# A change to a kernel

A Trainium2 kernel in raw Bass. Each change is traced through the code before it is run; then its result is given, and at the end why.

## The inputs

From the reference program:

~~~python
kernel_name = 'mk_sandwich_d1_jaxref_r8_6673c6'
_drawn_inputs = setup_inputs
def setup_inputs(seed: int=0):
    np.random.seed(seed)
    _w = jnp.asarray
    def _L0_attn_setup():
        import jax, jax.numpy as jnp
        import numpy as np
        N_FILTERS = 128
        N_HEADS = 16
        key = jax.random.key(seed)
        k1, k2, k3 = jax.random.split(key, 3)
        x = jax.random.normal(k1, (8, 128, N_FILTERS), dtype=jnp.float32)
        w_qkv = jax.random.normal(k2, (N_FILTERS, N_FILTERS * 3), dtype=jnp.float32) * (0.02 / N_FILTERS) ** 0.5
        w_out = jax.random.normal(k3, (N_FILTERS, N_FILTERS), dtype=jnp.float32) * (0.02 / N_FILTERS) ** 0.5
        return {'x': x, 'w_qkv': w_qkv, 'w_out': w_out}
    _L0_attn_in = _L0_attn_setup()
    def _L0_ffn_setup():
        import jax, jax.numpy as jnp
        import numpy as np
        B, S, D = (2, 128, 128)
        E, K, F, FS = (8, 2, 64, 128)
        key = jax.random.key(seed)
        ks = jax.random.split(key, 9)
        s = lambda k, shape, fan: jax.random.normal(k, shape, jnp.float32) * fan ** (-0.5)
        return {'x': jax.random.normal(ks[0], (B, S, D), jnp.float32), 'Wr': s(ks[1], (D, E), D), 'Wg': s(ks[2], (E, D, F), D), 'Wu': s(ks[3], (E, D, F), D), 'Wd': s(ks[4], (E, F, D), F), 'Sg': s(ks[5], (D, FS), D), 'Su': s(ks[6], (D, FS), D), 'Sd': s(ks[7], (FS, D), FS), 'expert_bias': jnp.zeros((E,), jnp.float32)}
    _L0_ffn_in = _L0_ffn_setup()
    _d = {'L0_attn_x': _L0_attn_in['x'], 'L0_attn_w_qkv': _L0_attn_in['w_qkv'], 'L0_attn_w_out': _L0_attn_in['w_out'], 'L0_ffn_Wr': _L0_ffn_in['Wr'], 'L0_ffn_Wg': _L0_ffn_in['Wg'], 'L0_ffn_Wu': _L0_ffn_in['Wu'], 'L0_ffn_Wd': _L0_ffn_in['Wd'], 'L0_ffn_Sg': _L0_ffn_in['Sg'], 'L0_ffn_Su': _L0_ffn_in['Su'], 'L0_ffn_Sd': _L0_ffn_in['Sd'], 'L0_ffn_expert_bias': _L0_ffn_in['expert_bias']}
    _x0 = _d['L0_attn_x']
    _d['L0_attn_x'] = jax.random.normal(jax.random.fold_in(jax.random.key(seed), 1), (16, 256, 128), dtype=_x0.dtype)
    del _x0
    return _d
def setup_inputs(seed=0):
    import zlib
    import numpy as np
    out = dict(_drawn_inputs(seed))
    spreads = {'L0_ffn_expert_bias': (0.0, 0.1)}
    factors = {}
    for name, (base, spread) in spreads.items():
        noise = np.random.default_rng([zlib.crc32(name.encode()), seed]).standard_normal(out[name].shape)
        drawn = base * np.exp(spread * noise) if base else spread * noise
        out[name] = jnp.asarray(drawn.astype(out[name].dtype))
    for name, factor in factors.items():
        out[name] = (out[name] * factor).astype(out[name].dtype)
    return out
~~~

## The kernel

This version passes the check below. Parts that the changes do not touch are left out, as marked.

~~~python
from contextlib import ExitStack
import concourse.bass as bass
from concourse import mybir
F32 = mybir.dt.float32
BF16 = mybir.dt.bfloat16
U32 = mybir.dt.uint32
ALU = mybir.AluOpType
ACT = mybir.ActivationFunctionType
AX = mybir.AxisListType
P = 128
EPS = 1e-5
SLOTS = 16
RING = 3
DMA = 16
PARTS_Q = [(0, 3), (0, 2), (0, 1)]
PARTS_K = [(0, 3), (1, 2), (2, 1)]
ROWS = 48
# ... lines 18 to 44 stand in the diff
    NB, N, D = x.shape
    E, _, F = Wg.shape
    H = 16
    DH = D // H
    TT = N // P
    SCALE = float(D) ** -0.5
    STEPS = NB + LAST_LAG
    LOOP_FROM = LAST_LAG + 1
    LOOP_TO = LOOP_FROM + RING * ((NB - LOOP_FROM) // RING)
    assert D == P and N == 256 and 2 * F == P and E == 8 and H * DH == D and NB >= LOOP_TO
    with ExitStack() as ctx:
        def sb(name, shape, dt=F32):
            return ctx.enter_context(nc.sbuf_tensor(name, shape, dt))
        def psum(name, shape):
            return ctx.enter_context(nc.psum_tensor(name, shape, F32))
        def sem(name):
            return ctx.enter_context(nc.semaphore(name))
        wqkv_sb = sb("wqkv_sb", [P, 3 * D])
        wqk_sb = sb("wqk_sb", [P, 2, P])
        wout_sb = sb("wout_sb", [P, D])
        wr_sb = sb("wr_sb", [P, E])
        wg_sb = sb("wg_sb", [P, CHUNKS, P])
        wu_sb = sb("wu_sb", [P, CHUNKS, P])
        wd_sb = sb("wd_sb", [P, CHUNKS, D])
        bias_sb = sb("bias_sb", [P, TT, E])
        ident = sb("ident", [P, P])
        iota_i = sb("iota_i", [P, E], mybir.dt.int32)
        iota = sb("iota", [P, E])
        mhalf = sb("mhalf", [P, TT])
# ... lines 74 to 86 stand in the diff
        pv_sb = sb("pv_sb", [P, 2, N])
        oc = sb("oc", [P, N])
        den = sb("den", [P, N])
        rden = sb("rden", [P, N])
        on = sb("on", [P, N])
        st = {L: sb(f"st{L}", [P, TT, 6]) for L in (1, 2, 3, 4)}
        mv = {L: sb(f"mv{L}", [P, TT, 2]) for L in (1, 2, 3, 4)}
# ... lines 94 to 103 stand in the diff
        top_v = sb("top_v", [P, TT, 8])
        top_i = sb("top_i", [P, TT, 8], U32)
# ... lines 106 to 114 left out
        th = sb("th", [P, 2, N])
# ... lines 116 to 118 left out
        s1p = [psum(f"s1p{n}", [P, TT, N]) for n in range(2)]
        s2p = [psum(f"s2p{n}", [P, TT, N]) for n in range(2)]
        pvp = psum("pvp", [P, 512])
        bank_a = psum("bank_a", [P, 512])
        bank_d = [psum(f"bank_d{n}", [P, 512]) for n in range(2)]
        qk_dram = [nc.dram_tensor(f"qk_dram{r}", [6, 2, DH, 8, N], BF16).ap() for r in range(RING)]
        max_dram = nc.dram_tensor("max_dram", [3, H, N], BF16).ap()
        pv_dram = nc.dram_tensor("pv_dram", [2, P, N], F32).ap()
        rw_dram = nc.dram_tensor("rw_dram", [E, N], F32).ap()
        wqkv_load = sem("wqkv_load")
        w_load = sem("w_load")
# ... lines 130 to 132 left out
        qk_stacked = sem("qk_stacked")
        max_spilled = sem("max_spilled")
        max_stacked = sem("max_stacked")
        pv_spilled = sem("pv_spilled")
        pv_loaded = sem("pv_loaded")
        rw_spilled = sem("rw_spilled")
        rw_loaded = sem("rw_loaded")
# ... lines 140 to 148 left out
        xT_copied = sem("xT_copied")
        qk_done = sem("qk_done")
        part1_done = sem("part1_done")
        rest1_done = sem("rest1_done")
# ... lines 153 to 155 left out
        v_copied = sem("v_copied")
        s1_done = sem("s1_done")
        max_done = sem("max_done")
        maxT_done = sem("maxT_done")
        max1_done = sem("max1_done")
        max_rest_done = sem("max_rest_done")
# ... lines 162 to 165 left out
        pv_done = sem("pv_done")
        pv_copied = sem("pv_copied")
# ... lines 168 to 173 stand in the diff
        router_done = sem("router_done")
        logits_done = sem("logits_done")
# ... lines 176 to 186 left out
        wT_copied = sem("wT_copied")
        gu_done = sem("gu_done")
        tanh_done = sem("tanh_done")
        ha_done = sem("ha_done")
# ... lines 191 to 196 stand in the diff
        vareps_done = {L: sem(f"vareps{L}_done") for L in (1, 2, 3, 4)}
        rstd_done = {L: sem(f"rstd{L}_done") for L in (1, 2, 3, 4)}
        applied = {L: sem(f"applied{L}") for L in (1, 2, 3, 4)}
        block = ctx.enter_context(nc.Block())
        def count(per, b, k=0):
            if isinstance(b, int):
                return per * min(b, NB) + (k if b < NB else 0) if b >= 0 else 0
            return b * per + k if per != 1 else b + k
        def some(n):
            return not isinstance(n, int) or n > 0
        def steps(eng, slots):
            for i in range(LOOP_FROM):
                slots(i, i % RING)
            with eng.Fori(LOOP_FROM, LOOP_TO - RING + 1, RING) as i:
                for r in range(RING):
                    slots(i + r if r else i, (LOOP_FROM + r) % RING)
            for i in range(LOOP_TO, STEPS):
                slots(i, i % RING)
        def live(b):
            return not isinstance(b, int) or 0 <= b < NB
        def due(i, s, name):
            lag, slot = WHEN[name]
# ... lines 219 to 224 stand in the diff
            def load_weights():
                sp.dma_start(wr_sb[:], Wr).then_inc(w_load, DMA)
                sp.dma_start(wg_sb[:, 4, :], Sg).then_inc(w_load, DMA)
                sp.dma_start(wu_sb[:, 4, :], Su).then_inc(w_load, DMA)
                sp.dma_start(wd_sb[:, 4, :], Sd).then_inc(w_load, DMA)
                for e2 in range(2):
                    es = slice(4 * e2, 4 * e2 + 4)
                    half = slice(F * e2, F * e2 + F)
                    sp.dma_start(wg_sb[:, 0:4, half], Wg[es].rearrange("c d f -> d c f")).then_inc(w_load, DMA)
                    sp.dma_start(wu_sb[:, 0:4, half], Wu[es].rearrange("c d f -> d c f")).then_inc(w_load, DMA)
                    sp.dma_start(wd_sb[half, 0:4, :], Wd[es].rearrange("c f d -> f c d")).then_inc(w_load, DMA)
                for t in range(TT):
                    sp.dma_start(bias_sb[:, t, :], bias.rearrange("(a e) -> a e", a=1).broadcast_to([P, E])).then_inc(w_load, DMA)
                for gj in range(8):
                    for u in range(2):
                        sp.dma_start(wout_sb[16 * gj + 8 * u:16 * gj + 8 * u + 8, :],
                                     w_out[64 * u + 8 * gj:64 * u + 8 * gj + 8, :]).then_inc(w_load, DMA)
            def slots(i, r):
                for s in range(SLOTS):
                    if due(i, s, "load_x"):
                        b = i
                        if some(n_wait := count(TT, b)):
                            sp.wait_ge(applied[1], n_wait)
                        sp.dma_start(x_sb[:], x[b].rearrange("(t p) d -> p t d", p=P)).then_inc(x_load, DMA)
# ... lines 249 to 259 stand in the diff
                        for u in range(2):
# ... lines 261 to 271 stand in the diff
                        sp.wait_ge(max3_done, count(1, b, 1))
                        sp.dma_start(max_dram.rearrange("a h n -> h a n"), mparts[:]).then_inc(max_spilled, DMA)
                    if due(i, s, "max_stack"):
                        b = i - lag("max_stack")
                        sp.wait_ge(max_spilled, count(DMA, b, DMA))
                        q = qs[(r - lag("max_stack")) % RING]
                        for u in range(2):
                            sp.dma_start(q[64 * u + ROWS:64 * u + ROWS_MAX], max_dram[:, 8 * u:8 * u + 8, :]).then_inc(max_stacked, DMA)
                    for g in range(2):
                        if due(i, s, f"pv_spill{g}"):
                            b = i - lag(f"pv_spill{g}")
                            sp.wait_ge(pv_copied, count(2, b, g + 1))
                            sp.dma_start(pv_dram[g], pv_sb[:, g, :]).then_inc(pv_spilled, DMA)
                    if due(i, s, "pv_load"):
                        b = i - lag("pv_load")
                        sp.wait_ge(pv_spilled, count(2 * DMA, b, 2 * DMA))
                        rows = pv_dram.rearrange("g (j k) n -> (g j) k n", k=32)
                        sp.dma_start(oc[:], rows[:, 0:16, :]).then_inc(pv_loaded, DMA)
                        sp.dma_start(den[:], rows[:, 16:32, :]).then_inc(pv_loaded, DMA)
                    if due(i, s, "load_x2"):
                        b = i - lag("load_x2")
                        if some(n_wait := count(1, b)):
                            sp.wait_ge(add2_done, n_wait)
                        sp.dma_start(x_res[:], x[b].rearrange("(t p) d -> p t d", p=P)).then_inc(x_res_load, DMA)
                    if due(i, s, "w_spill"):
                        b = i - lag("w_spill")
                        sp.wait_ge(wT_copied, count(1, b, 1))
                        sp.dma_start(rw_dram, rwT[:]).then_inc(rw_spilled, DMA)
                    if due(i, s, "w_load"):
                        b = i - lag("w_load")
                        sp.wait_ge(rw_spilled, count(DMA, b, DMA))
                        for e2 in range(2):
                            src = rw_dram[4 * e2:4 * e2 + 4].rearrange("(a c) n -> a (c n)", a=1).broadcast_to([F, 4 * N])
                            sp.dma_start(rwb[F * e2:F * e2 + F].rearrange("p c n -> p (c n)"), src).then_inc(rw_loaded, DMA)
                    if due(i, s, "store"):
                        b = i - lag("store")
                        sp.wait_ge(add4_done, count(1, b, 1))
                        sp.dma_start(out[b].rearrange("(t p) d -> p t d", p=P), x4[:]).then_inc(stored, DMA)
            steps(sp, slots)
            sp.wait_ge(stored, DMA * NB)
        @block.tensor
        def _(pe):
            pe.wait_ge(consts, 3)
            pe.wait_ge(wqk_done, 2)
            def s1(b, r, k):
                h = head_of(k)
                row = 64 * (h // 8)
                if k == 0:
                    pe.wait_ge(qk_stacked, count(12 * DMA, b, 12 * DMA))
                    pe.wait_ge(ones_done, 1) if isinstance(b, int) and b == 0 else None
                if some(n_wait := count(H, b, k - 1)):
                    pe.wait_ge(max_done, n_wait)
                for c in range(TT):
                    mm = pe.matmul(s1p[k % 2][:, c, :], qs[r][row:row + ROWS, h % 8, c * P:(c + 1) * P],
                                   ks[r][row:row + ROWS, h % 8, :], start=True, stop=True)
                mm.then_inc(s1_done, 1)
            def s2(b, r, k):
                h = head_of(k)
                row = 64 * (h // 8)
                if k == 0:
                    pe.wait_ge(max_stacked, count(2 * DMA, b, 2 * DMA))
                if some(n_wait := count(H, b, k - 1)):
                    pe.wait_ge(exp_done, n_wait)
                for c in range(TT):
                    mm = pe.matmul(s2p[k % 2][:, c, :], ks[r][row:row + ROWS_MAX, h % 8, c * P:(c + 1) * P],
                                   qs[r][row:row + ROWS_MAX, h % 8, :], start=True, stop=True)
                mm.then_inc(s2_done, 1)
            def pv(b, r, g, n):
                u, c = n // TT, n % TT
                if n == 0:
                    pe.wait_ge(exp_done, count(H, b, 8 * g + 8))
                    pe.wait_ge(v_copied, count(1, b, 1))
                    if some(n_wait := count(2, b, g)):
                        pe.wait_ge(pv_copied, n_wait)
                for j in range(4):
                    k = 8 * g + 2 * j + u
                    mm = pe.matmul(pvp[32 * j:32 * j + 32, 0:N], va[r][:, c, k, :], pr[:, k, c * N:(c + 1) * N],
                                   start=(n == 0), stop=(n == 3))
                if n == 3:
                    mm.then_inc(pv_done, 1)
            def slots(i, r):
                for s in range(SLOTS):
                    if due(i, s, "maxT"):
# ... lines 355 to 395 stand in the diff
                    if due(i, s, "proj"):
                        b = i - lag("proj")
# ... lines 398 to 405 stand in the diff
                        mm.then_inc(proj_done, 1)
# ... lines 407 to 413 stand in the diff
                        mm.then_inc(x3T_done, 1)
# ... lines 415 to 422 stand in the diff
                        mm.then_inc(router_done, 1)
                    for n in range(CHUNKS):
                        if due(i, s, f"gu{n}"):
                            b = i - lag(f"gu{n}")
# ... lines 427 to 444 stand in the diff
                    if due(i, s, "down"):
# ... lines 446 to 452 stand in the diff
                                mm = pe.matmul(bank_d[0][:, c * P:(c + 1) * P], src, wd_sb[:, n, :],
                                               start=(n == 0), stop=(n == CHUNKS - 1))
                        mm.then_inc(down_done, 1)
            steps(pe, slots)
        @block.scalar
# ... lines 458 to 466 stand in the diff
                        nc.scalar.activation(pr[:, k, :], s2p[k % 2][:].rearrange("p c n -> p (c n)"),
                                             ACT.Exp, scale=SCALE).then_inc(exp_done, 1)
                    if due(i, s, "max1"):
                        b = i - lag("max1")
# ... lines 471 to 473 left out
                        nc.scalar.activation(mparts[:, 0, :], bank_a[0:H, 0:N], ACT.Copy, scale=-1.0).then_inc(max1_done, 1)
                    if due(i, s, "max2"):
                        b = i - lag("max2")
                        act.wait_ge(max_rest_done, count(1, b, 1))
                        if some(n_wait := count(DMA, b)):
                            act.wait_ge(max_spilled, n_wait)
# ... lines 480 to 488 stand in the diff
                            act.wait_ge(qk_spilled, n_wait)
                        nc.scalar.copy(parts[:, 0:2, :].rearrange("p a n -> p (a n)"), bank_a[:]).then_inc(part1_done, 1)
                    if due(i, s, "part2"):
# ... lines 492 to 502 stand in the diff
                        cp.then_inc(v_copied, 1)
                    for g in range(2):
                        if due(i, s, f"pv_copy{g}"):
                            b = i - lag(f"pv_copy{g}")
                            act.wait_ge(pv_done, count(2, b, g + 1))
# ... lines 508 to 513 stand in the diff
                        if some(n_wait := count(CHUNKS, b)):
                            act.wait_ge(gu_done, n_wait)
                        nc.scalar.copy(x3T[:], bank_d[1][:, 0:N]).then_inc(x3T_copied, 1)
                    for n in range(CHUNKS):
                        if due(i, s, f"tanh{n}"):
                            b = i - lag(f"tanh{n}")
# ... lines 520 to 526 stand in the diff
                        if some(n_wait := count(1, b)):
                            act.wait_ge(gp2_done, n_wait)
                        nc.scalar.activation(ge[:], gd[:], ACT.Exp).then_inc(gexp_done, 1)
                    if due(i, s, "wT_copy"):
                        b = i - lag("wT_copy")
# ... lines 532 to 534 left out
                        nc.scalar.copy(rwT[:], bank_a[0:E, 0:N]).then_inc(wT_copied, 1)
            steps(act, slots)
        @block.vector
        def _(dve):
            for r in range(RING):
# ... lines 540 to 542 left out
            for r in range(RING):
                nc.vector.memset(va[r][:], 0.0).then_inc(zeroed, 1)
            dve.wait_ge(zeroed, RING)
            for r in range(RING):
                dst = va[r][:].rearrange("p c (x u) k -> p (c x) (u k)", u=2)
# ... lines 548 to 551 left out
            for n in range(2):
                nc.vector.tensor_copy(wqk_sb[:, n, :].rearrange("p (u d x) -> p u d x", u=2, d=DH),
                                      wqkv_sb[:, n * D:(n + 1) * D].rearrange("p (u x d) -> p u d x", u=2, x=8)).then_inc(wqk_done, 1)
            dve.wait_ge(iota_i_done, 1)
            nc.vector.tensor_copy(iota[:], iota_i[:]).then_inc(consts, 1)
            def stats(L, b, tiles):
                if some(n_wait := count(TT, b)):
                    dve.wait_ge(aggr_done[L], n_wait)
                for t in range(TT):
                    nc.vector.bn_stats(st[L][:, t, :], tiles(t)).then_inc(stats_done[L], 1)
            def apply(L, b, dst, tiles):
                dve.wait_ge(rstd_done[L], count(1, b, 1))
# ... lines 564 to 571 stand in the diff
                        b = i - lag("max_rest")
# ... lines 573 to 575 left out
                        nc.vector.scalar_tensor_tensor(out=mrest[:], in0=bank_a[0:H, 0:N], scalar=-1.0, in1=mparts[:, 0, :],
                                                       op0=ALU.mult, op1=ALU.subtract).then_inc(max_rest_done, 1)
                    for L in (1, 2, 3, 4):
                        if due(i, s, f"aggr{L}"):
                            b = i - lag(f"aggr{L}")
# ... lines 581 to 593 stand in the diff
                                nc.vector.bn_aggr(mv[L][:, t, :], st[L][:, t, :]).then_inc(aggr_done[L], 1)
                    if due(i, s, "stats1"):
                        dve.wait_ge(x_load, count(DMA, i, DMA))
                        stats(1, i, lambda t: x_sb[:, t, :])
                    if due(i, s, "apply1"):
                        if some(n_wait := count(1, i)):
                            dve.wait_ge(xT_done, n_wait)
                        apply(1, i, xn, lambda t: x_sb[:, t, :])
                    if due(i, s, "rest1"):
# ... lines 603 to 606 left out
                        nc.vector.tensor_tensor(rest[:], bank_a[:], parts[:, 0:2, :].rearrange("p a n -> p (a n)"),
                                                ALU.subtract).then_inc(rest1_done, 1)
                    if due(i, s, "recip"):
                        b = i - lag("recip")
                        dve.wait_ge(pv_loaded, count(2 * DMA, b, 2 * DMA))
                        if some(n_wait := count(1, b)):
                            dve.wait_ge(norm_done, n_wait)
# ... lines 614 to 626 stand in the diff
                        dve.wait_ge(add2_done, count(1, b, 1))
                        stats(3, b, lambda t: x2b[:, t, :])
                    if due(i, s, "apply3"):
                        b = i - lag("apply3")
                        x2b = x2[(r - lag("apply3")) % RING]
                        if some(n_wait := count(1, b)):
                            dve.wait_ge(x3T_done, n_wait)
                        apply(3, b, x3, lambda t: x2b[:, t, :])
                    if due(i, s, "top"):
                        b = i - lag("top")
# ... lines 637 to 639 left out
                        nc.vector.tensor_tensor(lg[:].rearrange("p t e -> p (t e)"), bank_d[0][:, 0:TT * E],
                                                bias_sb[:].rearrange("p t e -> p (t e)"), ALU.add).then_inc(logits_done, 1)
                        dve.wait_ge(consts, 3)
                        dve.wait_ge(logits_done, count(1, b, 1))
# ... lines 644 to 679 left out
                                                        ALU.is_equal, ALU.mult).then_inc(wa_done, 1)
# ... lines 681 to 687 stand in the diff
                            nc.vector.scalar_tensor_tensor(out=ha[:, n % 2, :], in0=th[:, n % 2, :], scalar=1.0, in1=bank[:, 0:N],
                                                           op0=ALU.add, op1=ALU.mult).then_inc(ha_done, 1)
                            dve.wait_ge(ha_done, count(CHUNKS, b, n + 1))
                            if some(n_wait := count(1, b)):
                                dve.wait_ge(down_done, n_wait)
                            nc.vector.scalar_tensor_tensor(out=hb[:, ORDER[n], :], in0=ha[:, n % 2, :], scalar=0.5, in1=bank[:, N:2 * N],
# ... lines 694 to 706 stand in the diff
            nc.gpsimd.memset(ident[:], 0.0).then_inc(ident_zeroed, 1)
            pool.wait_ge(ident_zeroed, 1)
            nc.gpsimd.affine_select(out=ident[:], in_=ident[:], compare_op=ALU.not_equal, fill=1.0, base=0,
# ... lines 710 to 712 left out
            def rstd(L, b):
# ... lines 714 to 718 left out
                if some(n_wait := count(TT, b)):
                    pool.wait_ge(applied[L], n_wait)
# ... lines 721 to 723 left out
            def slots(i, r):
                for s in range(SLOTS):
# ... lines 726 to 741 left out
                    if due(i, s, "norm"):
                        b = i - lag("norm")
                        pool.wait_ge(recip_done, count(1, b, 1))
                        if some(n_wait := count(1, b)):
                            pool.wait_ge(proj_done, n_wait)
                        nc.gpsimd.tensor_tensor(on[:], oc[:], rden[:], ALU.mult).then_inc(norm_done, 1)
                    if due(i, s, "add2"):
                        b = i - lag("add2")
                        pool.wait_ge(applied[2], count(TT, b, TT))
# ... lines 751 to 753 left out
                        nc.gpsimd.tensor_tensor(flat(x2[(r - lag("add2")) % RING]), flat(y2), flat(x_res), ALU.add).then_inc(add2_done, 1)
# ... lines 755 to 761 left out
                    for n in range(4):
                        if due(i, s, f"hw{n}"):
                            b = i - lag(f"hw{n}")
                            if n == 0:
                                pool.wait_ge(rw_loaded, count(2 * DMA, b, 2 * DMA))
# ... lines 767 to 775 left out
                        nc.gpsimd.tensor_tensor(flat(x4), flat(y4), flat(x2[(r - lag("add4")) % RING]), ALU.add).then_inc(add4_done, 1)
# ... lines 777 to 795 left out
~~~

## The check

Each version is built for the chip and then run in the instruction-level simulator with its race detector on. The run must end, and the outputs must be finite and agree with the reference within bounds. A version can fail by a data race, a semaphore race, a deadlock, NaN or inf, wrong values, a read of memory that it has not written, or a refusal by the build. The simulator fills memory that was never written with NaN and refuses most reads of bytes that still belong to an earlier tile.

## Change 1, to the kernel above

~~~diff
--- before.py
+++ after.py
@@ -18,27 +18,27 @@
 ROWS_MAX = 51
 CHUNKS = 5
 ORDER = [4, 0, 1, 2, 3]
-LAST_LAG = 5
-WHEN = {
-    "load_x": (0, 0), "stats1": (0, 2), "aggr1": (0, 3), "rstd1": (0, 2), "apply1": (0, 3), "xT": (0, 4),
-    "xT_copy": (0, 4), "qk": (0, 5), "part1": (0, 5), "rest1": (0, 6), "part2": (0, 7),
-    "part3": (0, 7), "spill": (0, 8), "stack": (0, 10), "v": (0, 13), "v_copy": (0, 14),
-    "maxT": (2, 1), "max1": (2, 1), "max_rest": (2, 2), "max2": (2, 2), "max3": (2, 3),
-    "max_spill": (2, 4), "max_stack": (2, 6),
-    "pv_copy0": (3, 5), "pv_copy1": (3, 13), "pv_spill0": (3, 6), "pv_spill1": (3, 14),
-    "pv_load": (4, 0), "recip": (4, 2), "norm": (4, 3), "proj": (4, 4), "load_x2": (4, 1),
-    "stats2": (4, 5), "aggr2": (4, 6), "rstd2": (4, 5), "apply2": (4, 6), "add2": (4, 6),
-    "stats3": (4, 7), "aggr3": (4, 8), "rstd3": (4, 7), "apply3": (4, 8), "x3T": (4, 9), "x3T_copy": (4, 9),
-    "router": (4, 11), "top": (4, 11), "gate_exp": (4, 12), "gates": (4, 13), "weights": (4, 13),
-    "wT": (4, 15), "wT_copy": (5, 0), "w_spill": (5, 0), "w_load": (5, 2),
-    "gu0": (4, 10), "gu1": (4, 12), "gu2": (4, 13), "gu3": (4, 14), "gu4": (4, 15),
-    "tanh0": (4, 10), "tanh1": (4, 12), "tanh2": (4, 13), "tanh3": (4, 14), "tanh4": (4, 15),
-    "h0": (4, 11), "h1": (4, 13), "h2": (4, 14), "h3": (4, 15), "h4": (5, 0),
-    "hw0": (5, 3), "hw1": (5, 3), "hw2": (5, 4), "hw3": (5, 4), "down": (5, 7),
-    "stats4": (5, 8), "aggr4": (5, 9), "rstd4": (5, 8), "apply4": (5, 9), "add4": (5, 9), "store": (5, 10),
+AT = {
+    "load_x": 0, "stats1": 2, "aggr1": 3, "rstd1": 3, "apply1": 5, "xT": 6, "xT_copy": 6,
+    "qk": 7, "part1": 8, "rest1": 9, "part2": 10, "part3": 11, "spill": 12, "stack": 20,
+    "v": 26, "v_copy": 27,
+    "s1": 27, "maxT": 44, "max1": 44, "max_rest": 45, "max2": 46, "max3": 47,
+    "max_spill": 48, "max_stack": 50,
+    "s2": 53, "pv0": 61, "pv_copy0": 65, "pv_spill0": 66, "pv1": 69, "pv_copy1": 73,
+    "pv_spill1": 74, "pv_load": 76, "recip": 78, "load_x2": 79, "norm": 80,
+    "proj": 82, "proj_copy": 83, "stats2": 84, "aggr2": 85, "rstd2": 85, "apply2": 87, "add2": 87,
+    "stats3": 89, "aggr3": 90, "rstd3": 90, "apply3": 92, "x3T": 93, "x3T_copy": 94,
+    "router": 95, "top": 96, "gate_exp": 97, "gates": 98, "weights": 99, "wT": 100, "wT_copy": 101,
+    "w_spill": 102, "w_load": 104,
+    "gu0": 95, "gu1": 98, "gu2": 100, "gu3": 101, "gu4": 103,
+    "tanh0": 96, "tanh1": 99, "tanh2": 101, "tanh3": 102, "tanh4": 104,
+    "h0": 97, "h1": 100, "h2": 102, "h3": 103, "h4": 105,
+    "hw0": 106, "hw1": 106, "hw2": 107, "hw3": 107, "down": 109, "down_copy": 110,
+    "stats4": 111, "aggr4": 112, "rstd4": 112, "apply4": 114, "add4": 115, "store": 116,
 }
-S2_SLOT = 8
-PV_WHEN = [[(3, 1), (3, 2), (3, 3), (3, 4)], [(3, 9), (3, 10), (3, 11), (3, 12)]]
+WHEN = {name: divmod(at, SLOTS) for name, at in AT.items()}
+LAST_LAG = max(AT.values()) // SLOTS
+BANK = [1, 1, 0, 1, 0]
 def head_of(k):
     return 8 * (k % 2) + k // 2
 def sandwich(nc, x, w_qkv, w_out, Wr, Wg, Wu, Wd, Sg, Su, Sd, bias, out):
@@ -74,13 +74,13 @@
         eps = sb("eps", [P, TT])
         x_sb = sb("x_sb", [P, TT, D])
         xn = sb("xn", [P, TT, D])
-        xT = sb("xT", [P, N])
+        xT = [sb(f"xT{r}", [P, N]) for r in range(RING)]
         parts = sb("parts", [P, 6, N], BF16)
         rest = sb("rest", [P, 2 * N])
         qs = [sb(f"qs{r}", [P, 8, N], BF16) for r in range(RING)]
         ks = [sb(f"ks{r}", [P, 8, N], BF16) for r in range(RING)]
         va = [sb(f"va{r}", [P, TT, H, 32]) for r in range(RING)]
-        mx = sb("mx", [P, TT, H])
+        mx = [sb(f"mx{r}", [P, TT, H]) for r in range(RING)]
         mparts = sb("mparts", [H, 3, N], BF16)
         mrest = sb("mrest", [H, N])
         pr = sb("pr", [P, H, 2 * N])
@@ -94,10 +94,12 @@
         vareps = {L: sb(f"vareps{L}", [P, TT]) for L in (1, 2, 3, 4)}
         rs = {L: sb(f"rs{L}", [P, TT]) for L in (1, 2, 3, 4)}
         x_res = sb("x_res", [P, TT, D])
+        proj = sb("proj", [P, TT, D])
         y2 = sb("y2", [P, TT, D])
         x2 = [sb(f"x2_{r}", [P, TT, D]) for r in range(RING)]
         x3 = sb("x3", [P, TT, D])
         x3T = sb("x3T", [P, N])
+        down = sb("down", [P, TT, D])
         y4 = sb("y4", [P, TT, D])
         x4 = sb("x4", [P, TT, D])
         lg = sb("lg", [P, TT, E])
@@ -168,6 +170,7 @@
         recip_done = sem("recip_done")
         norm_done = sem("norm_done")
         proj_done = sem("proj_done")
+        proj_copied = sem("proj_copied")
         add2_done = sem("add2_done")
         x3T_done = sem("x3T_done")
         x3T_copied = sem("x3T_copied")
@@ -191,6 +194,7 @@
         h_done = sem("h_done")
         hw_done = sem("hw_done")
         down_done = sem("down_done")
+        down_copied = sem("down_copied")
         add4_done = sem("add4_done")
         stats_done = {L: sem(f"stats{L}_done") for L in (1, 2, 3, 4)}
         aggr_done = {L: sem(f"aggr{L}_done") for L in (1, 2, 3, 4)}
@@ -219,6 +223,11 @@
             return slot == s and live(i - lag)
         def lag(name):
             return WHEN[name][0]
+        def turn(i, s, name, count):
+            for n in range(count):
+                l, slot = divmod(AT[name] + n, SLOTS)
+                if slot == s and live(i - l):
+                    yield l, n
         @block.sync
         def _(sp):
             sp.dma_start(wqkv_sb[:], w_qkv).then_inc(wqkv_load, DMA)
@@ -249,11 +258,14 @@
                         if isinstance(i, int) and i == 0:
                             load_weights()
                     if due(i, s, "spill"):
-                        b = i
+                        b = i - lag("spill")
                         sp.wait_ge(part3_done, count(1, b, 1))
                         sp.dma_start(qk_dram[r].rearrange("a u d x n -> (u d x) a n"), parts[:]).then_inc(qk_spilled, DMA)
                     if due(i, s, "stack"):
-                        b = i
+                        b = i - lag("stack")
+                        rb = (r - lag("stack")) % RING
+                        if isinstance(b, int) and live(b - 1):
+                            sp.wait_ge(s1_done, count(H, b - 1, 1))
                         if some(n_wait := count(H, b - 2)):
                             sp.wait_ge(s2_done, n_wait)
                         sp.wait_ge(qk_spilled, count(DMA, b, DMA))
@@ -261,11 +273,11 @@
                             row = 64 * u
                             for n in range(3):
                                 first, copies = PARTS_Q[n]
-                                src = qk_dram[r][2 * first:2 * (first + copies):2, u].rearrange("a d x n -> a d (x n)")
-                                sp.dma_start(qs[r][row:row + 8 * copies], src).then_inc(qk_stacked, DMA)
+                                src = qk_dram[rb][2 * first:2 * (first + copies):2, u].rearrange("a d x n -> a d (x n)")
+                                sp.dma_start(qs[rb][row:row + 8 * copies], src).then_inc(qk_stacked, DMA)
                                 first, copies = PARTS_K[n]
-                                src = qk_dram[r][2 * first + 1:2 * first + 2, u].rearrange("a d x n -> a d (x n)").broadcast_to([copies, DH, 8 * N])
-                                sp.dma_start(ks[r][row:row + 8 * copies], src).then_inc(qk_stacked, DMA)
+                                src = qk_dram[rb][2 * first + 1:2 * first + 2, u].rearrange("a d x n -> a d (x n)").broadcast_to([copies, DH, 8 * N])
+                                sp.dma_start(ks[rb][row:row + 8 * copies], src).then_inc(qk_stacked, DMA)
                                 row += 8 * copies
                     if due(i, s, "max_spill"):
                         b = i - lag("max_spill")
@@ -355,41 +367,45 @@
                         b = i - lag("maxT")
                         pe.wait_ge(max_done, count(H, b, H))
                         pe.wait_ge(v_copied, count(1, b + 1, 1))
-                        if some(n_wait := count(1, b - 3, 1)):
-                            pe.wait_ge(wT_copied, n_wait)
+                        if not live(b + 1) and live(b - 4):
+                            pe.wait_ge(wT_copied, count(1, b - 4, 1))
                         for c in range(TT):
-                            mm = pe.transpose(bank_a[0:H, c * P:(c + 1) * P], mx[:, c, :], ident[:])
+                            mm = pe.transpose(bank_a[0:H, c * P:(c + 1) * P], mx[(r - lag("maxT")) % RING][:, c, :], ident[:])
                         mm.then_inc(maxT_done, 1)
-                    if live(i - 1):
-                        s1(i - 1, (r - 1) % RING, s)
-                    b = i - 2 if s >= S2_SLOT else i - 3
-                    if live(b):
-                        s2(b, (r - (2 if s >= S2_SLOT else 3)) % RING, (s - S2_SLOT) % SLOTS)
+                    for l, k in turn(i, s, "s1", H):
+                        s1(i - l, (r - l) % RING, k)
+                    for l, k in turn(i, s, "s2", H):
+                        s2(i - l, (r - l) % RING, k)
                     for g in range(2):
-                        for n in range(4):
-                            l, slot = PV_WHEN[g][n]
-                            if slot == s and live(i - l):
-                                pv(i - l, (r - l) % RING, g, n)
+                        for l, n in turn(i, s, f"pv{g}", 4):
+                            pv(i - l, (r - l) % RING, g, n)
                     if due(i, s, "xT"):
                         b = i
                         pe.wait_ge(applied[1], count(TT, b, TT))
-                        if some(n_wait := count(1, b - 2, 1)):
-                            pe.wait_ge(max_rest_done, n_wait)
-                        if not live(b - 2):
-                            if some(n_wait := count(1, b - 1, 1)):
-                                pe.wait_ge(v_copied, n_wait)
+                        if live(b - 6):
+                            pe.wait_ge(wT_copied, count(1, b - 6, 1))
+                        elif live(b - 3):
+                            pe.wait_ge(max_rest_done, count(1, b - 3, 1))
+                        elif live(b - 2):
+                            pe.wait_ge(v_copied, count(1, b - 2, 1))
+                        elif live(b - 1):
+                            pe.wait_ge(rest1_done, count(1, b - 1, 1))
                         for c in range(TT):
                             mm = pe.transpose(bank_a[:, c * P:(c + 1) * P], xn[:, c, :], ident[:])
                         mm.then_inc(xT_done, 1)
                     if due(i, s, "qk"):
                         pe.wait_ge(xT_copied, count(1, i, 1))
                         for n in range(2):
-                            mm = pe.matmul(bank_a[:, n * N:(n + 1) * N], wqk_sb[:, n, :], xT[:], start=True, stop=True)
+                            mm = pe.matmul(bank_a[:, n * N:(n + 1) * N], wqk_sb[:, n, :], xT[r][:], start=True, stop=True)
                         mm.then_inc(qk_done, 1)
                     if due(i, s, "v"):
-                        pe.wait_ge(rest1_done, count(1, i, 1))
+                        b = i - lag("v")
+                        x_T = xT[(r - lag("v")) % RING]
+                        pe.wait_ge(rest1_done, count(1, b + 1, 1))
+                        if not live(b + 1) and live(b - 5):
+                            pe.wait_ge(wT_copied, count(1, b - 5, 1))
                         for c in range(TT):
-                            mm = pe.matmul(bank_a[:, c * P:(c + 1) * P], xT[:, c * P:(c + 1) * P],
+                            mm = pe.matmul(bank_a[:, c * P:(c + 1) * P], x_T[:, c * P:(c + 1) * P],
                                            wqkv_sb[:, 2 * D:3 * D].rearrange("p (u x d) -> p x u d", u=2, x=8),
                                            start=True, stop=True)
                         mm.then_inc(v_done, 1)
@@ -398,8 +414,8 @@
                         if isinstance(b, int) and b == 0:
                             pe.wait_ge(w_load, DMA * 28)
                         pe.wait_ge(norm_done, count(1, b, 1))
-                        if some(n_wait := count(CHUNKS, b - 1, 4)):
-                            pe.wait_ge(h_done, n_wait)
+                        if some(n_wait := count(1, b)):
+                            pe.wait_ge(logits_done, n_wait)
                         for c in range(TT):
                             mm = pe.matmul(bank_d[0][:, c * P:(c + 1) * P], on[:, c * P:(c + 1) * P], wout_sb[:],
                                            start=True, stop=True)
@@ -407,7 +423,7 @@
                     if due(i, s, "x3T"):
                         b = i - lag("x3T")
                         pe.wait_ge(applied[3], count(TT, b, TT))
-                        if some(n_wait := count(CHUNKS, b)):
+                        if some(n_wait := count(CHUNKS, b - 1, 4)):
                             pe.wait_ge(h_done, n_wait)
                         for c in range(TT):
                             mm = pe.transpose(bank_d[1][:, c * P:(c + 1) * P], x3[:, c, :], ident[:])
@@ -415,8 +431,8 @@
                     if due(i, s, "router"):
                         b = i - lag("router")
                         pe.wait_ge(x3T_copied, count(1, b, 1))
-                        if some(n_wait := count(TT, b)):
-                            pe.wait_ge(applied[4], n_wait)
+                        if some(n_wait := count(1, b)):
+                            pe.wait_ge(down_copied, n_wait)
                         for c in range(TT):
                             mm = pe.matmul(bank_d[0][:, c * E:(c + 1) * E], x3T[:, c * P:(c + 1) * P], wr_sb[:],
                                            start=True, stop=True)
@@ -427,18 +443,19 @@
                             c = ORDER[n]
                             if n == 0:
                                 pe.wait_ge(x3T_copied, count(1, b, 1))
-                            elif n == 1:
-                                pe.wait_ge(logits_done, count(1, b, 1))
+                            elif n == 2:
+                                pe.wait_ge(proj_copied, count(1, b + 1, 1))
+                                if not live(b + 1):
+                                    pe.wait_ge(logits_done, count(1, b, 1))
                             else:
-                                if some(n_wait := count(CHUNKS, b, n - 1)):
-                                    pe.wait_ge(h_done, n_wait)
-                            bank = bank_d[(n + 1) % 2]
+                                pe.wait_ge(h_done, count(CHUNKS, b, {1: 1, 3: 2, 4: 3}[n]))
+                            bank = bank_d[BANK[n]]
                             pe.matmul(bank[:, 0:N], wg_sb[:, c, :], x3T[:], start=True, stop=True)
                             pe.matmul(bank[:, N:2 * N], wu_sb[:, c, :], x3T[:], start=True, stop=True).then_inc(gu_done, 1)
                     if due(i, s, "wT"):
                         b = i - lag("wT")
                         pe.wait_ge(rw_done, count(1, b, 1))
-                        pe.wait_ge(v_copied, count(1, b + 4, 1))
+                        pe.wait_ge(max_rest_done, count(1, b + 3, 1))
                         for c in range(TT):
                             mm = pe.transpose(bank_a[0:E, c * P:(c + 1) * P], rw[:, c, :], ident[:])
                         mm.then_inc(wT_done, 1)
@@ -446,7 +463,6 @@
                         b = i - lag("down")
                         pe.wait_ge(hw_done, count(4, b, 4))
                         pe.wait_ge(h_done, count(CHUNKS, b, CHUNKS))
-                        pe.wait_ge(applied[2], count(TT, b + 1, TT))
                         for c in range(TT):
                             for n in range(CHUNKS):
                                 src = hw[:, n, c * P:(c + 1) * P] if n < 4 else hb[:, 4, c * P:(c + 1) * P]
@@ -458,9 +474,8 @@
         def _(act):
             def slots(i, r):
                 for s in range(SLOTS):
-                    b = i - 2 if s >= S2_SLOT else i - 3
-                    if live(b):
-                        k = (s - S2_SLOT) % SLOTS
+                    for l, k in turn(i, s, "s2", H):
+                        b = i - l
                         act.wait_ge(s2_done, count(H, b, k + 1))
                         if some(n_wait := count(2, b - 1, k // 8 + 1)):
                             act.wait_ge(pv_done, n_wait)
@@ -480,9 +495,9 @@
                         nc.scalar.copy(mparts[:, 1, :], mrest[:]).then_inc(max2_done, 1)
                     if due(i, s, "xT_copy"):
                         act.wait_ge(xT_done, count(1, i, 1))
-                        if some(n_wait := count(1, i)):
+                        if some(n_wait := count(1, i - 2)):
                             act.wait_ge(v_done, n_wait)
-                        nc.scalar.copy(xT[:], bank_a[:, 0:N]).then_inc(xT_copied, 1)
+                        nc.scalar.copy(xT[r][:], bank_a[:, 0:N]).then_inc(xT_copied, 1)
                     if due(i, s, "part1"):
                         act.wait_ge(qk_done, count(1, i, 1))
                         if some(n_wait := count(DMA, i)):
@@ -492,11 +507,11 @@
                         act.wait_ge(rest1_done, count(1, i, 1))
                         nc.scalar.copy(parts[:, 2:4, :].rearrange("p a n -> p (a n)"), rest[:]).then_inc(part2_done, 1)
                     if due(i, s, "v_copy"):
-                        b = i
+                        b = i - lag("v_copy")
                         act.wait_ge(v_done, count(1, b, 1))
                         if some(n_wait := count(2, b - 2)):
                             act.wait_ge(pv_done, n_wait)
-                        dst = va[r][:].rearrange("p c (x u) k -> p (c x) (u k)", u=2)
+                        dst = va[(r - lag("v_copy")) % RING][:].rearrange("p c (x u) k -> p (c x) (u k)", u=2)
                         for u in range(2):
                             cp = nc.scalar.copy(dst[:, :, 40 * u:40 * u + DH],
                                                 bank_a[:, 0:N].rearrange("p (x u d) -> p x u d", u=2, d=DH)[:, :, u, :])
@@ -508,6 +523,18 @@
                             if some(n_wait := count(2 * DMA, b - 1, DMA * (g + 1))):
                                 act.wait_ge(pv_spilled, n_wait)
                             nc.scalar.copy(pv_sb[:, g, :], pvp[:, 0:N]).then_inc(pv_copied, 1)
+                    if due(i, s, "proj_copy"):
+                        b = i - lag("proj_copy")
+                        act.wait_ge(proj_done, count(1, b, 1))
+                        if some(n_wait := count(TT, b)):
+                            act.wait_ge(applied[2], n_wait)
+                        nc.scalar.copy(proj[:].rearrange("p t d -> p (t d)"), bank_d[0][:, 0:N]).then_inc(proj_copied, 1)
+                    if due(i, s, "down_copy"):
+                        b = i - lag("down_copy")
+                        act.wait_ge(down_done, count(1, b, 1))
+                        if some(n_wait := count(TT, b)):
+                            act.wait_ge(applied[4], n_wait)
+                        nc.scalar.copy(down[:].rearrange("p t d -> p (t d)"), bank_d[0][:, 0:N]).then_inc(down_copied, 1)
                     if due(i, s, "x3T_copy"):
                         b = i - lag("x3T_copy")
                         act.wait_ge(x3T_done, count(1, b, 1))
@@ -520,7 +547,7 @@
                             act.wait_ge(gu_done, count(CHUNKS, b, n + 1))
                             if some(n_wait := count(CHUNKS, b, n - 1)):
                                 act.wait_ge(ha_done, n_wait)
-                            nc.scalar.activation(th[:, n % 2, :], bank_d[(n + 1) % 2][:, 0:N], ACT.Tanh, scale=0.5).then_inc(tanh_done, 1)
+                            nc.scalar.activation(th[:, n % 2, :], bank_d[BANK[n]][:, 0:N], ACT.Tanh, scale=0.5).then_inc(tanh_done, 1)
                     if due(i, s, "gate_exp"):
                         b = i - lag("gate_exp")
                         act.wait_ge(gd_done, count(1, b, 1))
@@ -564,8 +591,6 @@
                 for t in range(TT):
                     nc.vector.tensor_scalar(dst[:, t, :], tiles(t), mv[L][:, t, 0:1], rs[L][:, t:t + 1],
                                             ALU.subtract, ALU.mult).then_inc(applied[L], 1)
-            def half(bank):
-                return lambda t: bank[:, t * P:(t + 1) * P]
             def slots(i, r):
                 for s in range(SLOTS):
                     if due(i, s, "max_rest"):
@@ -581,13 +606,13 @@
                             dve.wait_ge(stats_done[L], count(TT, b, TT))
                             if some(n_wait := count(TT, b)):
                                 dve.wait_ge(applied[L], n_wait)
-                    if live(i - 1):
-                        b = i - 1
-                        dve.wait_ge(s1_done, count(H, b, s + 1))
-                        if s == 0:
-                            if some(n_wait := count(1, b)):
+                    for l, k in turn(i, s, "s1", H):
+                        b = i - l
+                        dve.wait_ge(s1_done, count(H, b, k + 1))
+                        if k == 0:
+                            if some(n_wait := count(1, b - 2)):
                                 dve.wait_ge(maxT_done, n_wait)
-                        nc.vector.tensor_reduce(mx[:, :, head_of(s)], s1p[s % 2][:], AX.X, ALU.max).then_inc(max_done, 1)
+                        nc.vector.tensor_reduce(mx[(r - l) % RING][:, :, head_of(k)], s1p[k % 2][:], AX.X, ALU.max).then_inc(max_done, 1)
                     for L in (1, 2, 3, 4):
                         if due(i, s, f"aggr{L}"):
                             for t in range(TT):
@@ -614,13 +639,13 @@
                         nc.vector.reciprocal(rden[:], den[:]).then_inc(recip_done, 1)
                     if due(i, s, "stats2"):
                         b = i - lag("stats2")
-                        dve.wait_ge(proj_done, count(1, b, 1))
-                        stats(2, b, half(bank_d[0]))
+                        dve.wait_ge(proj_copied, count(1, b, 1))
+                        stats(2, b, lambda t: proj[:, t, :])
                     if due(i, s, "apply2"):
                         b = i - lag("apply2")
                         if some(n_wait := count(1, b)):
                             dve.wait_ge(add2_done, n_wait)
-                        apply(2, b, y2, half(bank_d[0]))
+                        apply(2, b, y2, lambda t: proj[:, t, :])
                     if due(i, s, "stats3"):
                         b = i - lag("stats3")
                         x2b = x2[(r - lag("stats3")) % RING]
@@ -681,7 +706,7 @@
                     for n in range(CHUNKS):
                         if due(i, s, f"h{n}"):
                             b = i - lag(f"h{n}")
-                            bank = bank_d[(n + 1) % 2]
+                            bank = bank_d[BANK[n]]
                             dve.wait_ge(tanh_done, count(CHUNKS, b, n + 1))
                             if some(n_wait := count(CHUNKS, b, n - 1)):
                                 dve.wait_ge(h_done, n_wait)
@@ -694,13 +719,13 @@
                                                            op0=ALU.mult, op1=ALU.mult).then_inc(h_done, 1)
                     if due(i, s, "stats4"):
                         b = i - lag("stats4")
-                        dve.wait_ge(down_done, count(1, b, 1))
-                        stats(4, b, half(bank_d[0]))
+                        dve.wait_ge(down_copied, count(1, b, 1))
+                        stats(4, b, lambda t: down[:, t, :])
                     if due(i, s, "apply4"):
                         b = i - lag("apply4")
                         if some(n_wait := count(1, b)):
                             dve.wait_ge(add4_done, n_wait)
-                        apply(4, b, y4, half(bank_d[0]))
+                        apply(4, b, y4, lambda t: down[:, t, :])
             steps(dve, slots)
         @block.gpsimd
         def _(pool):
~~~

### Trace

1. The hunks in order.
 - `AT` replaces the table. `WHEN = divmod`, `LAST_LAG = 116 // 16 = 7`, `BANK = [1,1,0,1,0]`.
 - `xT` and `mx` become rings of 3. `proj`, `down`, `proj_copied` and `down_copied` are new. `turn` is new.
 - SP: spill and stack take their lag, and stack gains an `s1_done` wait for Python-int b.
 - PE: new bank_a waits on maxT, xT, v and wT; s1, s2 and pv come from `turn`; new bank_d waits on proj, x3T, router and gu; down loses its `applied[2]` wait.
 - ACT: exp by `turn`, ringed xT and va, `proj_copy`, `down_copy`, tanh bank.
 - DVE: ringed mx, norms read SBUF `proj` and `down`, `BANK` in h.

2. Loop bounds. LOOP_FROM = 8, LOOP_TO = 8 + 3·(8//3) = 14, STEPS = 23. Fori covers i = 8..13, where every lag up to 7 gives b ≥ 1 and b+1 ≤ 14. `live` returning True for symbolic b is therefore right, and NB = 16 ≥ 14 holds. Below, T = 16·b + AT.

3. bank_a. PE order in a step: wT(i-6) slot 4, xT(i) 6, qk 7, v(i-1) 10, maxT(i-2) 12.
 - wT waits `max_rest_done` for i-3, the preceding maxT. xT waits `wT_copied` for i-6. v waits rest1(i). maxT waits v_copied(i-1).
 - Early: xT(1) waits rest1(0), xT(2) waits v_copied(0), xT(3) waits max_rest(0).
 - Tail: v(15) at step 16 waits `wT_copied` 11, and maxT(15) at step 17 waits 12.
 - From step 19 wT(13) follows wT_copy(12). Router(13) waits down_copied(12), which needs hw(12), rw_loaded(12) and wT_copied(12). Closed.

4. bank_d[0] order: proj(b+1), gu2(b), gu4(b), down(b), router(b+1). The waits are logits(b), `proj_copied` b+2, h_done count 3 (h2), all five h, and `down_copied` for b. For b = 15, `if not live(b + 1)` adds logits 16. bank_d[1] order: x3T(b) after `count(CHUNKS, b - 1, 4)` = h3(b-1), then gu0 after x3T_copied, gu1 after h0, gu3 after h1. Each hand-over has a wait.

5. Rings. `xT_copy` waits v_done ≥ i-2, so v(i-3) has read the slot. mx at k == 0 waits maxT_done ≥ b-2, which is maxT(b-3). va waits pv_done ≥ 2(b-2). `proj` is written by `proj_copy` before `stats2`, and its reuse waits `applied[2]`; `down` is the same with `applied[4]`. ACT reading PSUM and writing SBUF is legal.

6. Stack. Does qk_stacked mix two blocks? stack(b) has T = 20 and s1(b-1,0) has T = 11, waiting for 192·b. For int b the new `s1_done` wait puts stack(b) after s1(b-1,0). In the loop, `s2_done ≥ 16(b-2)` means s2(b-3,15) at T = 20, later on PE than T = 11. The Trainium skill says matmuls complete in program order, so this holds.

7. Deadlock. Producer slots precede their consumers: stack(b) T = 20 waits s2(b-3,15) at T = 68-48 = 20 in the same slot, and that matmul needs nothing from a later SP item. exp(b,8) T = 61 needs pv1(b-1) at 56. v_copy 27 needs pv(b-3) at 24. wT 100 needs max_rest(b+3) at 93. gu2 100 needs proj_copy(b+1) at 99. No cycle appears.

8. pv_spilled. `pv_copy0(b)` waits `count(2 * DMA, b - 1, DMA)` = 32(b-1)+16, while both pv_spill0(b-1) and pv_spill1(b-1) increment it. pv_spill1 waits only on `pv_copied`, so both DMAs can be in flight. Can spill1's increments meet the wait meant for spill0? The Trainium skill (DMA page) states that two DMAs in flight on one semaphore may fill each other's count, and that completion is not FIFO per issuing engine. Something else must order it.

9. Before the change, pv_copy0(b) was at relative 53 and proj(b-1) at 68-16 = 52. s2(b,13) at 53 followed proj(b-1) on PE, and proj waited norm, recip, pv_loaded and hence all of pv_spilled(b-1). exp at 53 precedes pv_copy0 on ACT. This held for every b, the tail included.

10. After the change, pv_copy0(b) is at 65 and proj(b-1) at 66, one slot too late. Another chain: recip(b-1) at 62, then DVE max reduces from 63, then s1 at 65 (waits the reduce of 63), s2 at 65, exp at 65, pv_copy0. That closes middle blocks: for b = 13, T = 273 and s1(15) is live over T = 267..282.

11. The tail. For b = 14, pv_copy0 is at T = 289 (step 18, slot 1), recip(13) at 286, proj(13) at 290, and the last s1 at 282. Which other item carries recip(13) to PE or ACT by 289?
 - PE at 287: router(12) waits down_copied(11), and gu0(12) waits x3T_copied(12); both depend on items at 286 or before that do not follow recip(13).
 - ACT at 288: tanh0(12) waits gu_done and ha_done of h4(11) at 281.
 - gate_exp(12) at 289 waits on top(12) from 288, but stands after pv_copy in the slot's code.
 - norm(13) at 288 leads only to proj at 290; the SP wait of pv_load(13) at 284 reaches neither engine.
 Nothing orders it. The wait for 32·13+16 = 432 can be met by a mixture of spill0(13) (T = 274) and spill1(13) (T = 282). b = 15 repeats this at T = 305, wait 464.

12. The same lost chain exposes data. pv_copy0(14) may overwrite `pv_sb[:, 0]` under spill0(13). pv_spill0(14) at T = 290 writes `pv_dram[0]` while the pv_load(13) DMAs from 284 may still read it, since only `pv_copied` is waited. These follow from the unordered wait or come one slot after it.

13. Other shared DMA counts. max_stack(b+1) needs maxT(b+1) at 60, after s2(b,0) at 53. pv_load(b) overwrites `oc` only after pv1(b) at 72, which is behind proj(b-1) at 66. rwb reload sits behind router(b) and down_copied(b-1). All close.

14. Weighing. Banks, rings and the steady loop hold. The drain loses the order that s2 after proj used to give, and the first exposed point is the semaphore wait in pv_copy0(14), ahead of the `pv_dram` overlap. The forecast is a semaphore race, with a data race as the alternative. Leniency toward DMAs of one queue would let it pass, though the new `s1_done` wait guards exactly this kind of mixing.

Verdict before the run: it fails with a semaphore race (chance of passing: 36 in 100).

### Result

The version failed with a data race.

~~~text
RaceCondition: Single-core race (core 0)
WRITE(pv_dram) without proper synchronization with prior op READ(pv_dram) that updates pv_loaded to 464, but this WRITE only waited on pv_loaded >= 448. Both are SDMA packets (numbered per (queue, engine) ring, over the whole run, in the order their producers registered them): prior is packets on HWDGE queue of SP (qSPDynamicHW) engines 0,1,2,3,4,5,6,7 (#424 on engine 0); current is packets on HWDGE queue of SP (qSPDynamicHW) engines 0,1,2,3,4,5,6,7,8,9,10,11,12,13,14,15 (#427 on engine 0): the two DMAs spray these bytes over their engines differently (or the simulator does not know which engi [cut]
Prior Instruction I-687 :  SP DMACopy wait:S[pv_spilled]>=480 out=[dt.float32@oc_set:[[256, 128], [1, 1], [1, 256]]] in=[dt.float32@pv_dram_set:[[8192, 8], [256, 16], [1, 256]]] queue=qSPDynamicHW mode=Copy oob_is_err=True cce_op=AluOpType.bypass single_packet=False ant_dge_precooked=False  update:S[pv_loaded]+=16
Current Instruction I-692 :  SP DMACopy wait:S[pv_copied]>=31 out=[dt.float32@pv_dram_set:[[256, 128], [1, 256]]] in=[dt.float32@pv_sb_set:[[512, 128], [1, 256]]] queue=qSPDynamicHW mode=Copy oob_is_err=True cce_op=AluOpType.bypass single_packet=False ant_dge_precooked=True  update:S[pv_spilled]+=16
~~~

## Trying a fix

Step 12 found this overlap, naming block 14. The message shows block 15: `pv_copied` 31 is pv_spill0(15), while `pv_spilled` 480 and `pv_loaded` 464 are pv_load(14)'s first DMA; 448 covers only block 13. Waiting in pv_copy also closes step 11's mixed count, unlike a wait at the spill.

~~~diff
--- before.py
+++ after.py
@@ -521,6 +521,6 @@
                             b = i - lag(f"pv_copy{g}")
                             act.wait_ge(pv_done, count(2, b, g + 1))
-                            if some(n_wait := count(2 * DMA, b - 1, DMA * (g + 1))):
-                                act.wait_ge(pv_spilled, n_wait)
+                            if some(n_wait := count(2 * DMA, b)):
+                                act.wait_ge(pv_loaded, n_wait)
                             nc.scalar.copy(pv_sb[:, g, :], pvp[:, 0:N]).then_inc(pv_copied, 1)
                     if due(i, s, "proj_copy"):
~~~

Both loads of b-1 follow both spills, so `pv_loaded` at 32·b frees `pv_sb` and `pv_dram` before either copy and, through `pv_copied`, before either spill. pv_load(b) follows these copies, so the count cannot mix. pv_load(b-1) at 60 precedes pv_copy0(b) at 65 and needs nothing later, so no cycle appears. Block 0 skips the wait. Another lost order in the drain, behind left-out lines, remains the main risk. Chance of passing: 85 in 100.

The patched version passed the check.

The run confirms that the patched version passes the check; it was not run on a chip. The patch cures the fault and the mixed count, but also keeps each `pv_copy` from overlapping the previous block's load, which overwriting `pv_sb` alone did not require. The run does not test the cure of the mixed count alone. "448 covers only block 13" is false: 448 = 32·14 counts blocks 0 to 13. The printed code shows no other place to mend.

## Why change 1 failed

Nothing orders DMAs across engines, by the Trainium skill's DMA page. The load and the spill spray the same bytes of `pv_dram` differently, so their place in one queue does not order the spill's write behind the load's read. A chip could read overwritten rows (not run).

Before the change, proj(14) preceded s2(15,13) on PE, and exp led on to `pv_copy0`, so the spill stood behind recip's wait on the load.

The trace in hindsight. Step 14 ranked wrongly: the run reported a data race, its alternative. Step 12 had the right pair of lines, but for block 14, and put it below a semaphore race.

Step 12 wrote that only `pv_copied` is waited before pv_spill0(14), and so passed over SP's other waits. There, max_spill(15) is issued at 288, after pv_load(13) at 284, and max_stack(15) at 290, which stands before pv_spill0(14) in that slot's code, waits for its completion. Within one ring, a later packet's write comes after an earlier packet's read, so this likely covers the reads of pv_load(13) and explains why the report names block 15; the message does not say so. Block 15 has no later max_spill to cover pv_load(14). Listing SP's waits up to T = 306 would have shown the gap.

Step 11 also named the wrong chunk: for tanh0(12) `count(CHUNKS, b, n - 1)` is 59, which is h3(11) at 279, not h4(11) at 281. Its search for recip(13) is not changed by this.

Two DMAs in flight on one semaphore are a hazard by the DMA page, but the checker did not report the mix of steps 8 and 11. Both spills have the same shape on one queue, which by the DMA page does not order their completion. Step 11's "Nothing orders it" also passed over w_load(11). SP issues it at 280, after spill0(13) at 274, and down(11) at 285 and down_copy(11) at 286 stand behind its completion, ahead of pv_copy0(14) at 289. By the DMA page an engine's semaphore increment lands after that engine's earlier writes, so this likely closes the mixed count. In each ring the write of w_load(11) also comes after the read of spill0(13), so it likely covers the overwrite of `pv_sb` that step 12 feared. For block 15, w_load(12) at 296 and down_copy(12) at 302 do the same, but w_load(12) is issued before pv_load(14) at 300 and does not cover that load. The patched version no longer has that partial count: `count(2 * DMA, b)` on `pv_loaded` stands behind both spills of the previous block. The failing run did not show the hazard, so the pass alone does not prove that part.

To carry over. When a schedule change moves items in a software pipeline, check for each reused buffer, block by block through the drain, which order ahead of the overwrite covers the previous block's last read, since chains through other stages end at different blocks.
